# A change to a kernel

A Trainium2 kernel in Tile for eight cores. Each change is traced through the code before it is run; then its result is given, and at the end why.

## The inputs

From the reference program:

~~~python
kernel_name = 'mk_seq_preln_d1_jaxref_r4_785af5'
~~~

The reference program's inputs, by name, type and shape, before any split over the cores:

~~~text
L0_attn_x: bfloat16 [32, 512, 256]
L0_attn_Wq: bfloat16 [256, 256]
L0_attn_Wk: bfloat16 [256, 256]
L0_attn_Wv: bfloat16 [256, 256]
L0_attn_Wu: bfloat16 [256, 256]
L0_attn_bu: bfloat16 [256]
L0_ffn_W_r: bfloat16 [256, 256]
L0_ffn_W_k: bfloat16 [256, 256]
L0_ffn_W_v: bfloat16 [256, 256]
L0_ffn_mu_r: bfloat16 [256]
L0_ffn_mu_k: bfloat16 [256]
~~~

## The kernel

This version passes the check below.

~~~python
import numpy as np
from concourse import bass, mybir
BF = mybir.dt.bfloat16
F32 = mybir.dt.float32
ACT = mybir.ActivationFunctionType
ALU = mybir.AluOpType
NB = 4
T = 512
C = 256
NCORES = 8
def input_shard_spec():
    return {"L0_attn_x": (("core_a", "core_b", "hbm"), None, None)}
def _np_bf16(a):
    return a.astype(mybir.dt.np(BF))
def kernel(tc, ins, outs):
    nc = tc.nc
    x_d = ins["L0_attn_x"]
    out_d = outs[0]
    half = 128
    theta = (1.0 / 10000.0 ** (np.arange(half, dtype=np.float32) / np.float32(half))).astype(np.float32)
    ang = theta[:, None] * np.arange(T, dtype=np.float32)[None, :]
    cs_np = np.stack([np.cos(ang), np.sin(ang)], axis=1).astype(np.float32)
    cs_d = nc.inline_tensor(_np_bf16(cs_np.reshape(128, 2 * T)), name="rope_cs")
    id_d = nc.inline_tensor(_np_bf16(np.eye(128, dtype=np.float32)), name="ident")
    ET = mybir.EngineType
    from contextlib import ExitStack
    with ExitStack() as es:
        const = es.enter_context(tc.tile_pool(name="const", bufs=1))
        wk = es.enter_context(tc.tile_pool(name="wk", bufs=2))
        wkp = es.enter_context(tc.tile_pool(name="wkp", bufs=10))
        ps_s = es.enter_context(tc.tile_pool(name="ps_s", bufs=3, space=bass.MemoryType.PSUM))
        ps_av = es.enter_context(tc.tile_pool(name="ps_av", bufs=1, space=bass.MemoryType.PSUM))
        ps_m = es.enter_context(tc.tile_pool(name="ps_m", bufs=1, space=bass.MemoryType.PSUM))
        every = const.tile([128, 2 * NB, NCORES, 2 * C], BF, name="every")
        cc_ = es.enter_context(tc.collective(replica_groups=[list(range(8))], shared_outs=[every[:]], sems=2 * NB))
        es.enter_context(tc.manual_schedule(engines={ET.PE, ET.Activation, ET.DVE, ET.Pool, ET.SP}))
        def mt(shape, dt, name):
            return ps_m.tile(shape, dt, tag="m", name=name)
        def st_(shape, dt, name):
            return ps_s.tile(shape, dt, tag="s", name=name)
        xt = [const.tile([128, 4, C], BF, name=f"x{b}") for b in range(NB)]
        ident = const.tile([128, 128], BF, name="identb")
        cs = const.tile([128, 2, T], BF, name="cs")
        def load_x(b, t0, t1):
            nc.sync.dma_start(out=xt[b][:, t0:t1, :],
                              in_=x_d[b, 128 * t0:128 * t1].rearrange("(a p) c -> p a c", p=128))
        def load_w(name, perm, eng):
            w = const.tile([128, 2, C], BF, name="w_" + name)
            src = ins[name]
            pat = "(p a) c -> p a c" if perm else "(a p) c -> p a c"
            eng.dma_start(out=w[:], in_=src[:, :].rearrange(pat, a=2))
            return w
        load_x(0, 0, 2)
        w_q = load_w("L0_attn_Wq", True, nc.scalar)
        nc.scalar.dma_start(out=ident[:], in_=id_d[:, :])
        w_k = load_w("L0_attn_Wk", True, nc.scalar)
        load_x(0, 2, 4)
        nc.sync.dma_start(out=cs[:].rearrange("p a t -> p (a t)"), in_=cs_d[:, :])
        w_v = load_w("L0_attn_Wv", False, nc.sync)
        mhalf = const.tile([128, 4], F32, name="mhalf")
        nc.gpsimd.memset(mhalf[:], -0.5)
        qk = [const.tile([128, 4, 2, T], BF, name=f"qk{i}") for i in range(2)]
        va = [const.tile([128, 4, 16, 17], BF, name=f"va{i}") for i in range(2)]
        nc.vector.memset(qk[0][:].rearrange("p a b t -> p (a b t)").bitcast(F32), 0.0)
        nc.gpsimd.memset(va[0][:, :, :, 16:17], 1.0)
        late = {}
        def late_loads():
            for b in range(1, NB):
                load_x(b, 0, 4)
            late["w_u"] = load_w("L0_attn_Wu", False, nc.sync)
            late["wf_r"] = load_w("L0_ffn_W_r", False, nc.sync)
            late["wf_k"] = load_w("L0_ffn_W_k", False, nc.sync)
            late["wf_v"] = load_w("L0_ffn_W_v", False, nc.sync)
            mu = const.tile([128, 2, 2], F32, name="mu")
            nc.gpsimd.dma_start(out=mu[:, 0, :], in_=ins["L0_ffn_mu_r"][:].rearrange("(a p) -> p a", p=128))
            nc.gpsimd.dma_start(out=mu[:, 1, :], in_=ins["L0_ffn_mu_k"][:].rearrange("(a p) -> p a", p=128))
            bu = const.tile([128, C], F32, name="bu")
            nc.gpsimd.dma_start(out=bu[:], in_=ins["L0_attn_bu"][:].unsqueeze(0).broadcast_to([128, C]))
            nc.gpsimd.memset(qk[1][:].rearrange("p a b t -> p (a b t)").bitcast(F32), 0.0)
            nc.gpsimd.memset(va[1][:, :, :, 16:17], 1.0)
            late["mu"], late["bu"] = mu, bu
        def transpose_w(w, p):
            for cc in range(2):
                for dd in range(2):
                    nc.tensor.transpose(p[:, cc, dd * 128:(dd + 1) * 128], w[:, dd, cc * 128:(cc + 1) * 128], ident[:])
        def wt_tile(name):
            return const.tile([128, 2, C], BF, name="wt_" + name)
        ffw = {}
        def ffn_u():
            p = mt([128, 2, C], BF, "pw")
            transpose_w(late["w_u"], p)
            ffw["u"] = wt_tile("u")
            nc.vector.tensor_copy(ffw["u"][:], p[:])
        def ffn_plain(key):
            p = mt([128, 2, C], BF, "pw")
            transpose_w(late["wf_" + key], p)
            ffw[key] = wt_tile("f" + key)
            nc.vector.tensor_copy(ffw[key][:], p[:])
        def ffn_v():
            p = mt([128, 2, C], BF, "pw")
            transpose_w(late["wf_v"], p)
            ffw["v"] = wt_tile("v2")
            nc.vector.tensor_scalar_mul(ffw["v"][:], p[:], 0.5)
        def ln_stats(src, n):
            st = wk.tile([128, n, 6], F32, tag=f"st{n}", name="st")
            mv = wk.tile([128, n, 2], F32, tag=f"mv{n}", name="mv")
            rs = wk.tile([128, n], F32, tag=f"rs{n}", name="rs")
            for i in range(n):
                nc.vector.bn_stats(out=st[:, i, :], in_=src[:, i, :])
            for i in range(n):
                nc.vector.bn_aggr(out=mv[:, i, :], in_=st[:, i, :])
            nc.gpsimd.tensor_scalar(out=rs[:], in0=mv[:, :, 1], scalar1=1e-5, scalar2=None, op0=ALU.add)
            nc.gpsimd.tensor_tensor(out=rs[:], in0=rs[:], in1=mhalf[:, :n], op=ALU.pow)
            return mv, rs
        def ln_apply(src, n, out, mv, rs):
            for i in range(n):
                nc.vector.tensor_scalar(out=out[:, i, :], in0=src[:, i, :], scalar1=mv[:, i, 0:1],
                                        scalar2=rs[:, i:i + 1], op0=ALU.subtract, op1=ALU.mult)
        state = {}
        xnT = [None] * NB
        xb = [None] * NB
        def pre_stats(b):
            state["mv"] = ln_stats(xt[b], 4)
        def pre_apply(b):
            xn = wk.tile([128, 4, C], BF, tag="xn", name="xn")
            state["xn"] = xn
            ln_apply(xt[b], 4, xn, *state["mv"])
            pre_xb(b)
        def pre_xb(b):
            xb[b] = wk.tile([128, 4, C], F32, tag="xb", name="xb")
            for t in range(4):
                nc.gpsimd.tensor_tensor(out=xb[b][:, t, :], in0=xt[b][:, t, :], in1=late["bu"][:], op=ALU.add)
        def pre_xnT(b):
            xn = state["xn"]
            p = mt([128, 2, T], BF, "pxt")
            for cc in range(2):
                for t in range(4):
                    nc.tensor.transpose(p[:, cc, t * 128:(t + 1) * 128], xn[:, t, cc * 128:(cc + 1) * 128], ident[:])
            xnT[b] = wk.tile([128, 2, T], BF, tag="xnT", name="xnT")
            nc.vector.tensor_copy(xnT[b][:], p[:])
        def proj(b, w_i, e, p, t0, t1):
            wt = (wt_q, wt_k)[w_i]
            wtv = wt[:].rearrange("p a (e d) -> p a e d", e=2)
            for cc in range(2):
                nc.tensor.matmul(p, lhsT=wtv[:, cc, e, :], rhs=xnT[b][:, cc, t0:t1], start=(cc == 0), stop=(cc == 1))
        def pre_proj(b, w_i, e):
            if e == 0:
                state[("tt", w_i)] = wk.tile([128, 4, T], BF, tag="ropet", name="ropet")
            p = mt([128, T], F32, "pqk")
            proj(b, w_i, e, p[:], 0, T)
            eo = wk.tile([128, T], BF, tag="eo", name="eo")
            nc.vector.tensor_copy(eo[:], p[:])
            nc.vector.tensor_tensor(out=state[("tt", w_i)][:, 2 * e:2 * e + 2, :],
                                    in0=eo[:].unsqueeze(1).broadcast_to([128, 2, T]), in1=cs[:], op=ALU.mult)
        def rope(b, w0, w1, eng_re, eng_im, tt, t0, t1, tag, q2=None):
            n = t1 - t0
            pool = wk if tag == "f" else const
            re = pool.tile([128, w1 - w0, n], BF, tag="re" + tag, name="re")
            im = pool.tile([128, w1 - w0, n], BF, tag="im" + tag, name="im")
            eng_re.tensor_tensor(out=re[:], in0=tt[:, :, 0, :], in1=tt[:, :, 3, :], op=ALU.subtract)
            eng_im.tensor_tensor(out=im[:], in0=tt[:, :, 1, :], in1=tt[:, :, 2, :], op=ALU.add)
            for g in range(4):
                for r, (t_, q_) in enumerate(((re, nc.sync), (im, q2 or nc.sync))):
                    q_.dma_start(out=qk[b % 2][r:128:4, g, w0:w1, t0:t1], in_=t_[32 * g:32 * g + 32, :, :])
        def pre_v(b, tp, p=None, eng=None):
            if p is None:
                p = mt([128, 2, C], F32, "pv")
            for t in range(2):
                tok = (2 * tp + t) * 128
                for cc in range(2):
                    nc.tensor.matmul(p[:, t, :], lhsT=xnT[b][:, cc, tok:tok + 128], rhs=wt_v[:, cc, :],
                                     start=(cc == 0), stop=(cc == 1))
            if eng is None:
                nc.vector.tensor_copy(va[b % 2][:, 2 * tp:2 * tp + 2, :, 0:16],
                                      p[:].rearrange("p t (h d) -> p t h d", d=16))
            else:
                nc.scalar.copy(va[b % 2][:, 2 * tp:2 * tp + 2, :, 0:16],
                               p[:].rearrange("p t (h d) -> p t h d", d=16))
        x2T = [None] * NB
        def post_at(u):
            at = state[("attn", u)]
            p = mt([128, 2, 256], BF, "pat")
            for cc in range(2):
                for t in range(2):
                    nc.tensor.transpose(p[:, cc, t * 128:(t + 1) * 128], at[:, t, cc * 128:(cc + 1) * 128], ident[:])
            atT = wk.tile([128, 2, 256], BF, tag="atT", name="atT")
            nc.vector.tensor_copy(atT[:], p[:])
            state[("atT", u)] = atT
        def post_wu(u):
            b, qh = divmod(u, 2)
            atT = state[("atT", u)]
            p2 = mt([128, 2, C], F32, "pwu")
            for t in range(2):
                for cc in range(2):
                    nc.tensor.matmul(p2[:, t, :], lhsT=atT[:, cc, t * 128:(t + 1) * 128], rhs=ffw["u"][:, cc, :],
                                     start=(cc == 0), stop=(cc == 1))
            x1 = wk.tile([128, 2, C], F32, tag="x1", name="x1")
            nc.vector.tensor_tensor(out=x1[:], in0=p2[:], in1=xb[b][:, 2 * qh:2 * qh + 2, :], op=ALU.add)
            state[("x1", u)] = x1
            state["mv2"] = ln_stats(x1, 2)
        def post_apply(u):
            x2n = wk.tile([128, 2, C], BF, tag="x2n", name="x2n")
            ln_apply(state[("x1", u)], 2, x2n, *state["mv2"])
            state["x2n"] = x2n
        def post_x2T(u):
            b, qh = divmod(u, 2)
            x2n = state["x2n"]
            p = mt([128, 2, 256], BF, "px2")
            for cc in range(2):
                for t in range(2):
                    nc.tensor.transpose(p[:, cc, t * 128:(t + 1) * 128], x2n[:, t, cc * 128:(cc + 1) * 128], ident[:])
            if qh == 0:
                x2T[b] = wk.tile([128, 2, 2 + T], BF, tag="x2T", name="x2T")
                nc.vector.memset(x2T[b][:, :, 0:2], 0.0)
            o = 2 + 256 * qh
            xx = x2T[b]
            nc.vector.tensor_copy(xx[:, :, o:o + 256], p[:])
            dx = wk.tile([128, 2, 256], BF, tag="dx", name="dx")
            state["dx"] = dx
            nc.gpsimd.tensor_tensor(out=dx[:], in0=xx[:, :, o:o + 256], in1=xx[:, :, o - 1:o + 255], op=ALU.subtract)
            xk = wk.tile([128, 2, 256], BF, tag="xk", name="xk")
            xr = wk.tile([128, 2, 256], BF, tag="xr", name="xr")
            state[("xk", u)], state[("xr", u)] = xk, xr
            for cc in range(2):
                nc.gpsimd.tensor_scalar(out=xr[:, cc, :], in0=dx[:, cc, :], scalar1=late["mu"][:, 0, cc:cc + 1],
                                        scalar2=None, op0=ALU.mult)
            nc.gpsimd.tensor_tensor(out=xr[:], in0=xr[:], in1=xx[:, :, o - 1:o + 255], op=ALU.add)
        def post_xk(u):
            b, qh = divmod(u, 2)
            o = 2 + 256 * qh
            dx, xx, xk = state["dx"], x2T[b], state[("xk", u)]
            for cc in range(2):
                nc.vector.scalar_tensor_tensor(out=xk[:, cc, :], in0=dx[:, cc, :], scalar=late["mu"][:, 1, cc:cc + 1],
                                               in1=xx[:, cc, o - 1:o + 255], op0=ALU.mult, op1=ALU.add)
        def post_k(u):
            xk = state[("xk", u)]
            p = mt([128, 2, 256], F32, "pk")
            for f in range(2):
                for cc in range(2):
                    nc.tensor.matmul(p[:, f, :], lhsT=ffw["k"][:, cc, f * 128:(f + 1) * 128],
                                     rhs=xk[:, cc, :], start=(cc == 0), stop=(cc == 1))
            ks = wk.tile([128, 2, 256], BF, tag="ks", name="ks")
            rk = wk.tile([128, 2, 256], BF, tag="rk", name="rk")
            nc.vector.tensor_scalar_max(rk[:], p[:], 0.0)
            nc.vector.tensor_tensor(out=ks[:], in0=rk[:], in1=rk[:], op=ALU.mult)
            state[("ks", u)] = ks
        def post_r(u):
            xr = state[("xr", u)]
            p2 = mt([128, 2, C], F32, "pr")
            for t in range(2):
                for cc in range(2):
                    nc.tensor.matmul(p2[:, t, :], lhsT=xr[:, cc, 128 * t:128 * t + 128], rhs=ffw["r"][:, cc, :],
                                     start=(cc == 0), stop=(cc == 1))
            state["pr"] = p2
        def post_tanh(u):
            th = wk.tile([128, 2, C], F32, tag="th", name="th")
            nc.scalar.activation(th[:], state["pr"][:], ACT.Tanh, scale=0.5)
            state[("th", u)] = th
        def post_v2(u):
            b, qh = divmod(u, 2)
            ks, th, x1 = state[("ks", u)], state[("th", u)], state[("x1", u)]
            p = mt([128, 2, C], F32, "pv2")
            for t in range(2):
                for f in range(2):
                    nc.tensor.matmul(p[:, t, :], lhsT=ks[:, f, t * 128:(t + 1) * 128], rhs=ffw["v"][:, f, :],
                                     start=(f == 0), stop=(f == 1))
            o = wk.tile([128, 2, C], F32, tag="o", name="o")
            nc.vector.scalar_tensor_tensor(out=o[:], in0=th[:], scalar=1.0, in1=p[:], op0=ALU.add, op1=ALU.mult)
            y = wk.tile([128, 2 * C], BF, tag="y", name="y")
            nc.vector.tensor_tensor(out=y[:], in0=o[:].rearrange("p a c -> p (a c)"),
                                    in1=x1[:].rearrange("p a c -> p (a c)"), op=ALU.add)
            cc_.remote_dma_broadcast_einops(every[:, u], y[:], remote_sem=cc_.sems[u], repeat="R p f -> S p R f")
        def store(u):
            b, qh = divmod(u, 2)
            cc_.wait_inc(cc_.sems[u], 16, acquire=[every[:, u]])
            for t in range(2):
                o0 = qh * 256 + t * 128
                nc.sync.dma_start(
                    out=out_d[:, o0:o0 + 128, :].rearrange("(r b) p c -> b p r c", b=NB)[b],
                    in_=every[:, u, :, t * C:(t + 1) * C])
        NSLOT = 8 * 2 * NB
        order = [(g, kp) for g in range(4) for kp in range(2)]
        order0 = [(g, kp) for kp in range(2) for g in range(4)]
        def gk(k):
            return order0[k] if k < 8 else order[k % 8]
        s_tiles = {}
        p_tiles = {}
        def emit_S(k):
            u, i = divmod(k, 8)
            b, qh = divmod(u, 2)
            g, kp = gk(k)
            tl = [st_([128, 2, 2, 256], F32, "s") for _ in range(2)]
            for kl in range(2):
                for j in range(4):
                    kc = 2 * kp + kl
                    nc.tensor.matmul(tl[j // 2][:, j % 2, kl, :],
                                     lhsT=qk[b % 2][32 * j:32 * j + 32, g, 1, kc * 128:(kc + 1) * 128],
                                     rhs=qk[b % 2][32 * j:32 * j + 32, g, 0, qh * 256:(qh + 1) * 256],
                                     start=(kl == 0), stop=(kl == 1), skip_group_check=True)
            s_tiles[k] = tl
        def emit_exp(k, h):
            p = wkp.tile([128, 2, 2, 256], BF, tag="p", name="p")
            nc.scalar.activation(p[:], s_tiles[k][h][:], ACT.Exp, scale=0.25)
            p_tiles[(k, h)] = p
        def emit_AV(k, hh):
            u, i = divmod(k, 8)
            b, qh = divmod(u, 2)
            g, kp = gk(k)
            if (g % 2, kp, hh) == (0, 0, 0):
                state["av"] = ps_av.tile([128, 2, 8, 17], F32, tag="av", name="av")
                if g == 0:
                    state[("attn", u)] = wk.tile([128, 2, C], BF, tag="attn", name="attn")
            av = state["av"]
            p = p_tiles.pop((k, hh))
            for jj in range(2):
                j = 2 * hh + jj
                for kl in range(2):
                    for t in range(2):
                        first = (g % 2, kp, j, kl, t) == (0, 0, 0, 0, 0)
                        last = (g % 2, kp, j, kl, t) == (1, 1, 3, 1, 1)
                        nc.tensor.matmul(av[:, t, 4 * (g % 2) + j, :], lhsT=p[:, jj, kl, t * 128:(t + 1) * 128],
                                         rhs=va[b % 2][:, 2 * kp + kl, 4 * g + j, :], start=first, stop=last,
                                         skip_group_check=True)
            if (g % 2, kp, hh) == (1, 1, 1):
                rc = wk.tile([128, 2, 8, 1], F32, tag="rc", name="rc")
                nc.vector.reciprocal(rc[:], av[:, :, :, 16:17])
                hb = (g // 2) * 128
                nc.vector.tensor_tensor(
                    out=state[("attn", u)][:, :, hb:hb + 128].rearrange("p t (h d) -> p t h d", d=16),
                    in0=av[:, :, :, 0:16], in1=rc[:].broadcast_to([128, 2, 8, 16]), op=ALU.mult)
        av_plan = {k: ([], [(k - 1, 1), (k, 0)]) for k in range(NSLOT + 1)}
        for k in range(4, NSLOT + 1, 4):
            av_plan[k] = ([(k - 1, 1)], [(k, 0)] if k < NSLOT else [])
        av_plan.update({0: ([], [(0, 0)]), 1: ([], [(0, 1), (1, 0)]), 2: ([], [(1, 1)]), 3: ([], []), 4: ([], [(4, 0)]),
                        5: ([], [(4, 1), (5, 0)]), 6: ([(5, 1)], [(2, 0), (2, 1)]),
                        7: ([], [(3, 0), (3, 1), (6, 0)]), 8: ([(6, 1), (7, 0), (7, 1)], [(8, 0)])})
        jobs = {}
        def at(k, pos, fn):
            jobs.setdefault((k, pos), []).append(fn)
        def run(k, pos):
            for f in jobs.get((k, pos), []):
                f()
        for u in range(2 * NB):
            k0 = 8 * (u + 1)
            at(k0 + 1, "a", lambda u=u: post_at(u))
            at(k0 + 2, "a", lambda u=u: post_wu(u))
            at(k0 + 3, "c", lambda u=u: post_apply(u))
            at(k0 + 4, "a", lambda u=u: post_x2T(u))
            at(k0 + 5, "c", lambda u=u: post_xk(u))
            at(k0 + 6, "a", lambda u=u: post_k(u))
            at(k0 + 7, "a", lambda u=u: post_r(u))
            at(k0 + 7, "t", lambda u=u: post_tanh(u))
            at(k0 + 8, "b", lambda u=u: post_v2(u))
            at(k0 + 11, "b", lambda u=u: store(u))
        at(0, "b", late_loads)
        at(4, "a", ffn_u)
        at(5, "a", lambda: ffn_plain("k"))
        at(6, "a", lambda: ffn_plain("r"))
        at(7, "b", ffn_v)
        at(5, "b", lambda: pre_xb(0))
        for b in range(1, NB):
            k0 = 16 * (b - 1)
            d = 3 if b == 1 else 0
            at(k0 + d, "c", lambda b=b: pre_stats(b))
            at(k0 + 1 + d, "c", lambda b=b: pre_apply(b))
            at(k0 + 3 + d, "b", lambda b=b: pre_xnT(b))
            at(k0 + 4 + d, "b", lambda b=b: pre_proj(b, 0, 0))
            at(k0 + 5 + d, "b", lambda b=b: pre_proj(b, 0, 1))
            at(k0 + 5 + d, "b", lambda b=b: rope(b, 0, 1, nc.gpsimd, nc.gpsimd, state[("tt", 0)][:].unsqueeze(1), 0, T, "f"))
            at(k0 + 7 + d, "b", lambda b=b: pre_proj(b, 1, 0))
            at(k0 + 8 + d, "a", lambda b=b: pre_proj(b, 1, 1))
            at(k0 + 8 + d, "b", lambda b=b: rope(b, 1, 2, nc.gpsimd, nc.vector, state[("tt", 1)][:].unsqueeze(1), 0, T, "f"))
            at(k0 + 11, "b", lambda b=b: pre_v(b, 0))
            at(k0 + 13, "a", lambda b=b: pre_v(b, 1))
        pq = st_([128, 2, C], BF, "pwq")
        transpose_w(w_q, pq)
        wt_q = wt_tile("q")
        nc.scalar.copy(wt_q[:], pq[:])
        pk_ = st_([128, 2, C], BF, "pwk")
        transpose_w(w_k, pk_)
        wt_k = wt_tile("k")
        nc.scalar.copy(wt_k[:], pk_[:])
        wt_v = wt_tile("v")
        xnT[0] = wk.tile([128, 2, T], BF, tag="xnT", name="xnT")
        xn0 = wk.tile([128, 4, C], BF, tag="xn", name="xn")
        mvs = [ln_stats(xt[0][:, 2 * h:2 * h + 2, :], 2) for h in range(2)]
        def half_xnT(h):
            ln_apply(xt[0][:, 2 * h:2 * h + 2, :], 2, xn0[:, 2 * h:2 * h + 2, :], *mvs[h])
            p = mt([128, 2, 256], BF, "pxt")
            for cc in range(2):
                for t in range(2):
                    nc.tensor.transpose(p[:, cc, t * 128:(t + 1) * 128], xn0[:, 2 * h + t, cc * 128:(cc + 1) * 128], ident[:])
            nc.vector.tensor_copy(xnT[0][:, :, 256 * h:256 * h + 256], p[:])
        def half_proj(h, w_i, alloc, tt):
            for e in range(2):
                pp = alloc([128, 256], F32, "pqk")
                proj(0, w_i, e, pp[:], 256 * h, 256 * h + 256)
                nc.vector.tensor_tensor(out=tt[:, 2 * e:2 * e + 2, :], in0=pp[:].unsqueeze(1).broadcast_to([128, 2, 256]),
                                        in1=cs[:, :, 256 * h:256 * h + 256], op=ALU.mult)
        def second_half(w_i):
            tt = const.tile([128, 1, 4, 256], BF, tag="tth1", name="tth1")
            half_proj(1, w_i, mt, tt[:, 0])
            rope(0, w_i, w_i + 1, nc.vector, nc.vector, tt, 256, 512, "h1")
        half_xnT(0)
        tt0 = const.tile([128, 2, 4, 256], BF, name="tth0")
        half_proj(0, 0, st_, tt0[:, 0])
        half_proj(0, 1, st_, tt0[:, 1])
        rope(0, 0, 2, nc.vector, nc.vector, tt0, 0, 256, "h0", q2=nc.scalar)
        pv = mt([128, 2, C], BF, "pwv")
        transpose_w(w_v, pv)
        nc.scalar.copy(wt_v[:], pv[:])
        pre_v(0, 0, eng=nc.scalar)
        emit_S(0)
        emit_exp(0, 0)
        emit_exp(0, 1)
        half_xnT(1)
        at(0, "a", lambda: second_half(1))
        at(1, "a", lambda: second_half(0))
        at(2, "a", lambda: pre_v(0, 1))
        for k in range(NSLOT + 12):
            if k + 1 < NSLOT:
                emit_S(k + 1)
                emit_exp(k + 1, 0)
            pa, pb = av_plan.get(k, ([], []))
            for w in pa:
                emit_AV(*w)
            run(k, "c")
            run(k, "a")
            for w in pb:
                emit_AV(*w)
            run(k, "b")
            run(k, "t")
            if k + 1 < NSLOT:
                emit_exp(k + 1, 1)
~~~

## The check

Each version is built for the chip and then run in the instruction-level simulator with its race detector on. The run must end, and the outputs must be finite and agree with the reference within bounds. A version can fail by a data race, a semaphore race, a deadlock, NaN or inf, wrong values, a read of memory that it has not written, or a refusal by the build. The simulator fills memory that was never written with NaN and refuses most reads of bytes that still belong to an earlier tile. Tile gives a tile its slot at its first write; tiles of one tag take their slots in the order in which the code first writes them, while other ready work may be reordered; a deadlock over slots is found when the kernel is built.

## Change 1, to the kernel above

~~~diff
--- before.py
+++ after.py
@@ -109,7 +109,7 @@
                 nc.vector.bn_stats(out=st[:, i, :], in_=src[:, i, :])
             for i in range(n):
                 nc.vector.bn_aggr(out=mv[:, i, :], in_=st[:, i, :])
-            nc.gpsimd.tensor_scalar(out=rs[:], in0=mv[:, :, 1], scalar1=1e-5, scalar2=None, op0=ALU.add)
+            nc.vector.tensor_scalar(out=rs[:], in0=mv[:, :, 1], scalar1=1e-5, scalar2=None, op0=ALU.add)
             nc.gpsimd.tensor_tensor(out=rs[:], in0=rs[:], in1=mhalf[:, :n], op=ALU.pow)
             return mv, rs
         def ln_apply(src, n, out, mv, rs):
@@ -125,10 +125,10 @@
             xn = wk.tile([128, 4, C], BF, tag="xn", name="xn")
             state["xn"] = xn
             ln_apply(xt[b], 4, xn, *state["mv"])
-            pre_xb(b)
-        def pre_xb(b):
-            xb[b] = wk.tile([128, 4, C], F32, tag="xb", name="xb")
-            for t in range(4):
+        def pre_xb(b, t0):
+            if t0 == 0:
+                xb[b] = wk.tile([128, 4, C], F32, tag="xb", name="xb")
+            for t in range(t0, t0 + 2):
                 nc.gpsimd.tensor_tensor(out=xb[b][:, t, :], in0=xt[b][:, t, :], in1=late["bu"][:], op=ALU.add)
         def pre_xnT(b):
             xn = state["xn"]
@@ -328,12 +328,9 @@
                 nc.vector.tensor_tensor(
                     out=state[("attn", u)][:, :, hb:hb + 128].rearrange("p t (h d) -> p t h d", d=16),
                     in0=av[:, :, :, 0:16], in1=rc[:].broadcast_to([128, 2, 8, 16]), op=ALU.mult)
-        av_plan = {k: ([], [(k - 1, 1), (k, 0)]) for k in range(NSLOT + 1)}
-        for k in range(4, NSLOT + 1, 4):
-            av_plan[k] = ([(k - 1, 1)], [(k, 0)] if k < NSLOT else [])
-        av_plan.update({0: ([], [(0, 0)]), 1: ([], [(0, 1), (1, 0)]), 2: ([], [(1, 1)]), 3: ([], []), 4: ([], [(4, 0)]),
-                        5: ([], [(4, 1), (5, 0)]), 6: ([(5, 1)], [(2, 0), (2, 1)]),
-                        7: ([], [(3, 0), (3, 1), (6, 0)]), 8: ([(6, 1), (7, 0), (7, 1)], [(8, 0)])})
+        av_plan = {k: [(k - 1, 0), (k - 1, 1)] for k in range(1, NSLOT + 1)}
+        for k, src in ((3, ()), (4, ()), (5, (4,)), (6, (5,)), (7, (2, 3)), (8, (6, 7))):
+            av_plan[k] = [(i, h) for i in src for h in range(2)]
         jobs = {}
         def at(k, pos, fn):
             jobs.setdefault((k, pos), []).append(fn)
@@ -344,20 +341,21 @@
             k0 = 8 * (u + 1)
             at(k0 + 1, "a", lambda u=u: post_at(u))
             at(k0 + 2, "a", lambda u=u: post_wu(u))
-            at(k0 + 3, "c", lambda u=u: post_apply(u))
-            at(k0 + 4, "a", lambda u=u: post_x2T(u))
-            at(k0 + 5, "c", lambda u=u: post_xk(u))
-            at(k0 + 6, "a", lambda u=u: post_k(u))
-            at(k0 + 7, "a", lambda u=u: post_r(u))
-            at(k0 + 7, "t", lambda u=u: post_tanh(u))
-            at(k0 + 8, "b", lambda u=u: post_v2(u))
-            at(k0 + 11, "b", lambda u=u: store(u))
+            at(k0 + 4, "c", lambda u=u: post_apply(u))
+            at(k0 + 5, "a", lambda u=u: post_x2T(u))
+            at(k0 + 6, "c", lambda u=u: post_xk(u))
+            at(k0 + 7, "a", lambda u=u: post_k(u))
+            at(k0 + 8, "a", lambda u=u: post_r(u))
+            at(k0 + 8, "t", lambda u=u: post_tanh(u))
+            at(k0 + 9, "b", lambda u=u: post_v2(u))
+            at(k0 + 12, "b", lambda u=u: store(u))
         at(0, "b", late_loads)
         at(4, "a", ffn_u)
         at(5, "a", lambda: ffn_plain("k"))
         at(6, "a", lambda: ffn_plain("r"))
         at(7, "b", ffn_v)
-        at(5, "b", lambda: pre_xb(0))
+        at(5, "b", lambda: pre_xb(0, 0))
+        at(6, "b", lambda: pre_xb(0, 2))
         for b in range(1, NB):
             k0 = 16 * (b - 1)
             d = 3 if b == 1 else 0
@@ -365,13 +363,15 @@
             at(k0 + 1 + d, "c", lambda b=b: pre_apply(b))
             at(k0 + 3 + d, "b", lambda b=b: pre_xnT(b))
             at(k0 + 4 + d, "b", lambda b=b: pre_proj(b, 0, 0))
-            at(k0 + 5 + d, "b", lambda b=b: pre_proj(b, 0, 1))
-            at(k0 + 5 + d, "b", lambda b=b: rope(b, 0, 1, nc.gpsimd, nc.gpsimd, state[("tt", 0)][:].unsqueeze(1), 0, T, "f"))
-            at(k0 + 7 + d, "b", lambda b=b: pre_proj(b, 1, 0))
-            at(k0 + 8 + d, "a", lambda b=b: pre_proj(b, 1, 1))
-            at(k0 + 8 + d, "b", lambda b=b: rope(b, 1, 2, nc.gpsimd, nc.vector, state[("tt", 1)][:].unsqueeze(1), 0, T, "f"))
+            at(k0 + 6 + d, "b", lambda b=b: pre_proj(b, 0, 1))
+            at(k0 + 6 + d, "b", lambda b=b: rope(b, 0, 1, nc.gpsimd, nc.gpsimd, state[("tt", 0)][:].unsqueeze(1), 0, T, "f"))
+            at(k0 + 8 + d, "b", lambda b=b: pre_proj(b, 1, 0))
+            at(k0 + 9 + d, "b" if d else "a", lambda b=b: pre_proj(b, 1, 1))
+            at(k0 + 9 + d, "b", lambda b=b: rope(b, 1, 2, nc.gpsimd, nc.vector, state[("tt", 1)][:].unsqueeze(1), 0, T, "f"))
             at(k0 + 11, "b", lambda b=b: pre_v(b, 0))
-            at(k0 + 13, "a", lambda b=b: pre_v(b, 1))
+            at(k0 + 14, "a", lambda b=b: pre_v(b, 1))
+            at(k0 + 12, "c", lambda b=b: pre_xb(b, 0))
+            at(k0 + 14, "c", lambda b=b: pre_xb(b, 2))
         pq = st_([128, 2, C], BF, "pwq")
         transpose_w(w_q, pq)
         wt_q = wt_tile("q")
@@ -421,12 +421,9 @@
             if k + 1 < NSLOT:
                 emit_S(k + 1)
                 emit_exp(k + 1, 0)
-            pa, pb = av_plan.get(k, ([], []))
-            for w in pa:
-                emit_AV(*w)
             run(k, "c")
             run(k, "a")
-            for w in pb:
+            for w in av_plan.get(k, ()):
                 emit_AV(*w)
             run(k, "b")
             run(k, "t")
~~~

### Trace

1. The hunks in order.
   - `ln_stats`: the `+1e-5` moves from Pool to DVE (`rs`, `mv`, tags `rs2`/`rs4`).
   - `pre_xb` takes `t0`, fills two token blocks per call, and leaves `pre_apply` (tag `xb`, 2 slots).
   - `av_plan` becomes one list per k, with AV later (tag `p` 10 slots, `av` 1 slot).
   - Post jobs from `post_apply` on move one k later, `store` to `k0 + 12` (tags `m`, `th`, `y`, `every`, `cc_.sems`).
   - `pre_xb(0, ·)` splits over k=5 and k=6.
   - `pre_proj` (but for `pre_proj(b, 0, 0)`), `rope` and the second `pre_v` move later, and `pre_xb(b, ·)` gets its own slots.
   - The main loop loses `pa`; AV runs between "a" and "b".

2. `nc.vector.tensor_scalar(out=rs[:], in0=mv[:, :, 1], ...)` is fp32 SBUF to SBUF with a stride of two elements, legal on DVE. Its DVE neighbours are the `bn_aggr` calls that write `mv`; Pool then does the `pow`. Tile puts the waits on `mv` and `rs`, and Pool's `pow` is still the last writer before `ln_apply`. Closed.

3. Is `xb` complete before it is read? `xb[0]` is written at k=5 (t=0,1) and k=6 (t=2,3); `post_wu(0)` reads blocks 0:2 at k=10 and `post_wu(1)` reads 2:4 at k=18. `xb[1]` is written at k=12 and 14, read at 26 and 34. `xb[2]` is written at 28 and 30, after `xb[0]`'s last reader at 18. `xb[3]` is written at 44 and 46, after `xb[1]`'s last reader at 34. `late["bu"]` is set at k=0. All four blocks have a writer, and two slots suffice.

4. New `av_plan`: k=1 gives slot 0, k=2 slot 1, k=3 and k=4 nothing, k=5 slot 4, k=6 slot 5, k=7 slots 2 and 3, k=8 slots 6 and 7, k=9 slot 8, and so on to k=64 with slot 63. Every one of the 64 slots occurs once, each with h=0 then h=1.
   For unit 0, `order0` makes slots 0,1,4,5 equal (g0,kp0),(g1,kp0),(g0,kp1),(g1,kp1), then 2,3,6,7 the same for g2 and g3. `state["av"]` is made at slots 0 and 2, and `reciprocal` runs at slots 5 and 7. So one `av` group is finished before the next starts, and the `start` flag is on its first matmul. From slot 8 on the order is (g,kp), with groups at i=0..3 and 4..7. Closed for the single `av` bank: PE's next group waits for DVE's reads, emitted earlier.

5. Tag `p`: how many tiles live in code order? Before the loop 2; k=0 ends with 4; k=1 peaks at 5 and ends with 4; k=2 the same; k=3 ends with 6; k=4 with 8; k=5 starts with `exp(6,0)` at 9, drops to 7 after slot 4, ends at 8; k=6 and k=7 also peak at 9; k=8 ends at 4. Ten slots cover 9 if slots come from a free pool. If they rotated strictly, tile (7,0) would need (2,0), read only at k=7, and S(8) ahead of it would need exp(7,0), which would be a cycle. Tile's slot allocation is from a free pool, so this is no cycle.

6. Does `post_at(u)` find `attn`? The last AV of unit u is slot 8u+7 at k=8u+8, after which DVE writes the second half; `post_at(u)` is at 8u+9 "a". For u=7 that is k=64 and k=65. Closed.

7. Tag `m` has one slot. `post_r(u)` writes "pr" at k=8u+16 "a", and `post_tanh` reads it at "t" of the same k. At k=24 "b", `pre_proj(2,1,0)` takes the next `m` tile before the tanh is emitted, and at k=40 likewise. Does that cycle? PE waits for the tanh; the tanh on ACT needs only the "pr" matmuls, `th`'s slot (its reader two units back is done) and, ahead of it on ACT, `exp(25,0)`, which needs S(25). S(25) and "pr" are earlier on PE. The tanh therefore runs and PE goes on. At k=16, 32, 48, 56, 64 and 72 no other `m` user lies between. Closed.

8. The pre jobs: for b=1, `pre_proj` lands at 7, 9, 11 and 12, `rope` at 9 and 12, each after its second `pre_proj` in list order; S(16) is emitted at k=15. For b=2, `rope` is at 22 and 25, S(32) at k=31, and the last reader of `qk[0]` for b=0 is S(15) at k=14. For b=3, `rope` is at 38 and 41, S(48) at 47, with S(31) at 30 before it. `va`: b=1 is written at 11 and 14, AV(16) at 17; b=2 at 27 and 30, after AV(15) at 16; b=3 at 43 and 46, after AV(31) at 32. All order well.

9. Post state names: `state["mv2"]` is set at 8u+10 and used at 8u+12; `x2n` 8u+12 to 8u+13; `dx` 8u+13 to 8u+14; `x1` is read last by `post_v2` at 8u+17, and the `x1` tile two units later is written at 8u+26. No name is overwritten before use.

10. Does the loop reach every job? The loop line `for k in range(NSLOT + 12):` is outside every hunk, with `NSLOT = 8 * 2 * NB` = 64, so k runs 0..75. For u=0, k0=8 and the store is at k=20; for u=3, k0=32 and it is at 44; for u=6, k0=56 and it is at 68. For u=7, k0 = 8*8 = 64: `post_r` at 72, `post_v2` at 73, and `at(k0 + 12, "b", lambda u=u: store(u))` at k=76. The last trip is k=75, and `run` is the only consumer of `jobs`. So `store(7)` is never emitted.

11. What does that leave out? `store(7)` has b=3, qh=1: rows 256..511 of batch rows with index 3 modulo 4, `out_d[:, 256:512, :]` in that slice. No other call writes them, since `store(u)` is the only writer of `out_d` and each u has its own (b, qh). The wait `cc_.wait_inc(cc_.sems[7], 16, acquire=[every[:, 7]])` goes with it, so the last broadcast into `every[:, 7]` is sent at k=73 but never waited for in the printed code. Whether closing the collective context objects to that is not printed.

12. Consequence: one eighth of each output stays unwritten. No on-chip instruction reads it, so the run can reach its end, and the output then holds the fill of never-written memory, which is NaN.

13. Weighing. Steps 2 to 9 close. The missing `store(7)` is certain on every schedule. NaN in the output is the most direct result; a refusal or race report over the unwaited broadcast on `sems[7]` is possible but rests on unseen code, and wrong values would need the output to be prefilled with finite numbers. Forecast: the version fails with NaN in the unwritten rows.

Verdict before the run: it produces NaN or inf (chance of passing: 3 in 100).

### Result

The version failed with a semaphore race.

~~~text
concourse.bass_interp.WorkerRaceCondition: Worker process crashed during simulation: 1 (exit code 1), 2 (exit code 1), 4 (exit code 1), 5 (exit code 1), 6 (exit code 1)
Worker 1 raised bass_rust.SemaphoreRace: Pool (I-5657) clears semaphore 108:collective_7_88 from 12 to 0 but is not ordered after these increments of it, which may then land after it:
core 0 (I-3177) (incremented it to 2)
core 3 (I-3177) (incremented it to 4)
core 5 (I-3177) (incremented it to 6)
core 7 (I-3177) (incremented it to 8)
core 4 (I-3177) (incremented it to 10)
core 1 (I-3177) (incremented it to 12)
(The other workers' errors are in this exception's `raised`, and on stderr.)
~~~

## Trying a fix

Step 10 found it: `store(7)` sits at k=76, beyond the last trip 75. Without its `wait_inc`, nothing orders the increments on `collective_7_88`, likely `cc_.sems[7]`, before the clear by Pool (I-5657). The printed 12 are six senders' 2 each, of 16 in all.

~~~diff
--- before.py
+++ after.py
@@ -418,5 +418,5 @@
         at(1, "a", lambda: second_half(0))
         at(2, "a", lambda: pre_v(0, 1))
-        for k in range(NSLOT + 12):
+        for k in range(NSLOT + 13):
             if k + 1 < NSLOT:
                 emit_S(k + 1)
~~~

The loop now reaches k=76, so `store(7)` declares 16 on `cc_.sems[7]` and its two output DMAs wait for `every[:, 7]`. That orders all eight senders before the clear and writes the missing rows. At k=76 the guards emit no S, exp or AV, and no tile is added. The remaining risk is a numerical fault that the crash hid, in the moved jobs; the steps that order them hold. Chance of passing: 94 in 100.

The patched version passed the check.

The run confirms that trip k=76 suffices for the check: `store(7)` is emitted, the semaphore race is gone and the outputs agree; the patched version was not run on a chip. The patch cures the fault for the check and gives up none of the change. Keeping `store` at `k0 + 11`, after `post_v2` at `k0 + 9`, would also fit the old bound, at the price of one line; no run tested that.

## Why change 1 failed

Of the arrivals on a collective's semaphores, only announced counts are waited for at the end of a Tile kernel. That rule is settled from the tools' source. `store` holds the only `wait_inc` in the printed code, so a unit without its store has an unannounced count, although its broadcast is still sent. Before the change the last store stood at k0 + 11 = 75, the last trip of `range(NSLOT + 12)`, which protected the last unit with no trip to spare.

On a chip. The checker objects to the clear; on a chip the rows of `store(7)` would stay unwritten as well (not run).

The trace in hindsight. Steps 10 and 11 found the cause. Step 13 then ranked the effects wrongly: it called NaN in the output "the most direct result" and put the semaphore race down to "unseen code". The outputs are compared only after the run ends, and the unordered clear stopped the simulation first. Step 11 already held what was needed: the broadcast adds to `cc_.sems[7]`, and no printed line waits for it.

Step 12's "can reach its end" did not hold under the detector. The pass of the patched version bears out steps 5 and 7: the build found no deadlock over the `p` tiles or the single `m` slot. Steps 2 to 4, 6, 8 and 9 stand likewise.

To carry over. When jobs are shifted later in a software-pipelined loop, recompute the last unit's index against the loop bound; if the dropped job holds a `wait_inc` whose broadcast is still sent, expect the unannounced semaphore to fail before the missing output does.
